# A change to a kernel

A Trainium2 kernel in Tile. Each change is traced through the code before it is run; then its result is given, and at the end why.

## The inputs

The reference program's inputs, by name, type and shape:

~~~text
x: float32 [1, 256, 512]
ctx_2048: float32 [1, 4096, 512]
L0_xattn_wq: float32 [512, 2048]
L0_xattn_wk: float32 [512, 512]
L0_xattn_wv: float32 [512, 512]
L0_xattn_wo: float32 [2048, 512]
L0_xattn_wk_ctx: float32 [512, 512]
L0_xattn_wv_ctx: float32 [512, 512]
L0_xattn_q_norm_w: float32 [128]
L0_xattn_k_norm_w: float32 [128]
L0_attn_W_in: float32 [2320, 512]
L0_attn_conv_w: float32 [1280, 4]
L0_attn_conv_b: float32 [1280]
L0_attn_dt_bias: float32 [16]
L0_attn_A_log: float32 [16]
L0_attn_D: float32 [16]
L0_attn_norm_weight: float32 [1024]
L0_attn_W_out: float32 [512, 1024]
L0_ffn_gate_w: float32 [512, 32]
L0_ffn_wg: float32 [32, 512, 192]
L0_ffn_wu: float32 [32, 512, 192]
L0_ffn_wd: float32 [32, 192, 512]
L0_ffn_sg: float32 [512, 384]
L0_ffn_su: float32 [512, 384]
L0_ffn_sd: float32 [384, 512]
~~~

## The kernel

This version passes the check below. Parts that the changes do not touch are left out, as marked.

~~~python
from contextlib import ExitStack
import numpy as np
import concourse.bass as bass
import concourse.tile as tile
from concourse import mybir
from concourse.ap import dram_disjoint_views
from concourse.masks import make_identity
from concourse._compat import with_exitstack
FP = mybir.dt.float32
U32 = mybir.dt.uint32
I32 = mybir.dt.int32
AF = mybir.ActivationFunctionType
# ... lines 13 to 15 left out
P = 128
L = 256
NT = L // P
DM = 512
KD = DM // P
T = 4096
CK = 512
NC = T // CK
NH = 16
NKV = 4
REP = NH // NKV
HD = 128
HALF = HD // 2
SCALE = 1.0 / float(np.sqrt(HD))
THETA = 10000.0
MASKED = -1.0e30
# ... lines 32 to 45 left out
REST = FE - P
NP = NE // 2
WGU = KD * 2 * FE
# ... lines 49 to 51 left out
ROUNDS = L // P
def rope_tables():
    inv = (1.0 / np.float32(THETA) ** (np.arange(0, HD, 2, dtype=np.float32) / np.float32(HD))).astype(np.float32)
    freqs = np.outer(np.arange(L, dtype=np.float32), inv).astype(np.float32)
    return np.stack([np.cos(freqs), np.sin(freqs)], axis=1).astype(np.float32)
@with_exitstack
def perceiver_layer(ctx: ExitStack, tc: tile.TileContext, a: dict, out: bass.AP):
    nc = tc.nc
    V, S, G, TE = nc.vector, nc.scalar, nc.gpsimd, nc.tensor
    early = ctx.enter_context(tc.tile_pool(name="early", bufs=1))
    const = ctx.enter_context(tc.tile_pool(name="const", bufs=1))
    nw = const.tile([1, 2, HD], FP, name="nw")
    S.dma_start(nw[:, 0, :], a["q_norm_w"].unsqueeze(0))
    S.dma_start(nw[:, 1, :], a["k_norm_w"].unsqueeze(0))
    x_sb = const.tile([P, NT, DM], FP, name="x_sb")
# ... lines 67 to 75 stand in the diff
    V.tensor_tensor(nb[:, 0:1], nb[:, 0:1], nb[:, 1:2], ALU.mult)
    small_scores = const.tile([1, 1], I32, name="small_scores")
    V.tensor_scalar(small_scores, nb[:, 0:1], BOUND / float(np.sqrt(HD)), None, ALU.is_le)
    ident = const.tile([P, P], FP, name="ident")
    make_identity(nc, ident)
    ones = const.tile([P, P], FP, name="ones")
    G.memset(ones, 1.0)
    mhalf = const.tile([P, NH], FP, name="mhalf")
    G.memset(mhalf, -0.5)
    cmask = const.tile([P, P], FP, name="cmask")
    G.memset(cmask, 0.0)
    G.affine_select(out=cmask, in_=cmask, compare_op=ALU.is_ge, fill=MASKED, base=0,
                    pattern=[[-1, P]], channel_multiplier=1)
    upper = const.tile([P, P], FP, name="upper")
    G.memset(upper, 1.0)
    G.affine_select(out=upper, in_=upper, compare_op=ALU.is_ge, fill=0.0, base=0,
                    pattern=[[1, P]], channel_multiplier=-1)
    xg = tc.dram_tile((ROUNDS * NE * P, DM), FP, name="xg")
    ye = tc.dram_tile(((NE + 1) * P, DM), FP, name="ye")
    ye2 = tc.dram_tile(((NE + 1) * P, DM), FP, name="ye2")
    qw_bc = const.tile([P, HD], FP, name="qw_bc")
    S.dma_start(qw_bc, a["q_norm_w"].partition_broadcast(P))
    kw_bc = const.tile([P, HD], FP, name="kw_bc")
    S.dma_start(kw_bc, a["k_norm_w"].partition_broadcast(P))
    kw_col = const.tile([P, 1], FP, name="kw_col")
    S.dma_start(kw_col, a["k_norm_w"].unsqueeze(1))
    def layer(ctx, bounded):
        small = ctx.enter_context(tc.tile_pool(name="small", bufs=4))
        wpool = ctx.enter_context(tc.tile_pool(name="wpool", bufs=6))
        kvp = ctx.enter_context(tc.tile_pool(name="kvp", bufs=2))
        keep = ctx.enter_context(tc.tile_pool(name="keep", bufs=1))
        xn = keep.tile([P, NT, DM], FP, name="xn")
        xT = keep.tile([P, KD, L], FP, name="xT")
        oacc = keep.tile([P, NT, NKV, REP * P], FP, name="oacc")
        lacc = keep.tile([P, NT, NKV, REP * P], FP, name="lacc")
        conv_w = keep.tile([P, XCT, CONV], FP, name="conv_w")
        conv_b = keep.tile([P, XCT], FP, name="conv_b")
        norm_w = keep.tile([P, DIT], FP, name="norm_w")
# ... lines 114 to 119 left out
        def carve(tl, *shapes):
            dims = " ".join(f"d{i}" for i in range(len(tl.shape) - 1))
            tl = tl if len(tl.shape) == 2 else tl.rearrange(f"p {dims} -> p ({dims})")
            out, at = [], 0
            for shape in shapes:
                n = int(np.prod(shape))
                v = tl[:, at:at + n]
                at += n
                if len(shape) == 2:
                    v = v.rearrange("p (a b) -> p a b", b=shape[1])
                elif len(shape) == 3:
                    v = v.rearrange("p (a b c) -> p a b c", b=shape[1], c=shape[2])
                out.append(v)
            assert at <= tl.shape[1]
            return out
        def ring(views):
            state = [0]
            def take():
                state[0] += 1
                return views[(state[0] - 1) % len(views)]
            return take
        def wpiece(src, name):
            n = src.shape[1]
            w = wpool.tile([P, KD, 512], FP, tag="w", name=name)
            nc.sync.dma_start(w[:, :, :n], src.rearrange("(k p) n -> p k n", p=P))
            return w
        def power_half(dst, src, scale, eps, n):
            v = small.tile([P, NH], FP, tag="pv", name="pv")
            V.tensor_scalar(v[:, :n], src, scale, eps, ALU.mult, ALU.add)
            G.tensor_tensor(dst, v[:, :n], mhalf[:, :n], ALU.pow)
        def layernorm(t):
            st = small.tile([P, 6], FP, tag="bn", name="bn")
            V.bn_stats(st, x_sb[:, t, :])
            mv = small.tile([P, 2], FP, tag="mv", name="mv")
            V.bn_aggr(mv, st)
            rs = small.tile([P, 1], FP, tag="rs", name="rs")
            power_half(rs, mv[:, 1:2], 1.0, 1e-5, 1)
            V.tensor_scalar(xn[:, t, :], x_sb[:, t, :], mv[:, 0:1], rs, ALU.subtract, ALU.mult)
        def turn_xn(t, tp):
            for k in range(KD):
                TE.transpose(tp[:, k * P:(k + 1) * P], xn[:, t, k * P:(k + 1) * P], ident)
            V.tensor_copy(xT[:, :, t * P:(t + 1) * P], tp.rearrange("p (k n) -> p k n", k=KD))
        def project(ps, lhs, rhs_of):
            for k in range(KD):
                TE.matmul(ps, lhs(k), rhs_of(k), start=(k == 0), stop=(k == KD - 1))
        actx = ctx.enter_context(ExitStack())
        pool = lambda name, bufs, **kw: actx.enter_context(tc.tile_pool(name=name, bufs=bufs, **kw))
# ... lines 167 to 172 left out
        qT = qp.tile([P, NT, NH, P], FP, tag="qT", name="qT")
        aT = qT
        ctx_tiles = {0: ctx0}
        def load_ctx(c):
            ct = ctxp.tile([P, KD, CK], FP, tag="ctx", name="ctx")
            nc.sync.dma_start(ct, a["ctxT"][:, c * CK:(c + 1) * CK].rearrange("(k p) n -> p k n", p=P))
            ctx_tiles[c] = ct
        wk = wpiece(a["wk"], "wk")
        wq = [wpiece(a["wq"][:, 0:512], "wq0")]
        wv = wpiece(a["wv"], "wv")
        wq += [wpiece(a["wq"][:, j * 512:(j + 1) * 512], f"wq{j}") for j in range(1, 4)]
        load_ctx(1)
        def head_rms(raw, r):
            sq = krp.tile([P, REP, HD], FP, tag="sq", name="sq")
            G.tensor_tensor(sq, raw, raw, ALU.mult)
            ss = small.tile([P, REP], FP, tag="ss", name="ss")
# ... lines 189 to 195 stand in the diff
            kv[c + 1] = (kT, v)
            kns = {}
            def key_piece(i):
                ps = ps_mm.tile([P, 512], FP, tag="mm", name="ps_k")
                project(ps, lambda k: ct[:, k, i * P:(i + 1) * P], lambda k: wkc[:, k, :])
                raw = krp.tile([P, NKV, HD], FP, tag="kraw", name="kraw")
                S.copy(raw, ps.rearrange("p (h d) -> p h d", d=HD))
                r = small.tile([P, REP], FP, tag="r", name="r")
                head_rms(raw, r)
                kn = krp.tile([P, NKV, HD], FP, tag="kn", name="kn")
                G.tensor_tensor(kn, raw, r.unsqueeze(2).to_broadcast([P, NKV, HD]), ALU.mult)
                kns[i] = kn
            def key_transpose(i):
                tp = ps_tp.tile([P, NKV, P], FP, tag="tp", name="kTp")
                kn = kns.pop(i)
                for h in range(NKV):
                    TE.transpose(tp[:, h, :], kn[:, h, :], ident)
                S.activation(kT[:, :, i * P:(i + 1) * P], tp, AF.Copy, scale=kw_col)
# ... lines 214 to 258 stand in the diff
            o = norm_rope(ps.rearrange("p (h d) -> p h d", d=HD), t, tb)
            def turn():
                tp = ps_tp.tile([P, REP, P], FP, tag="tp", name="selfT")
                for h in range(REP):
                    TE.transpose(tp[:, h, :], o[:, h, :], ident)
                S.copy(dst, tp)
            return turn
# ... lines 266 to 290 stand in the diff
            e0, e1 = n * per, min((n + 1) * per, ROUNDS * NE)
            nc.sync.dma_start(xg[e0 * P:e1 * P, :].rearrange("(e p) d -> p e d", p=P),
                              xn[:, 0:1, :].to_broadcast([P, e1 - e0, DM]))
            if n == 0:
                for y in (ye, ye2):
                    nc.sync.dma_start(y[(NE - TAIL) * P:, :].rearrange("(e p) d -> p e d", p=P),
                                      xn[:, 0:1, :].to_broadcast([P, TAIL + 1, DM]))
        S.dma_start(conv_w, a["conv_w"])
        S.dma_start(conv_b, a["conv_b"])
        S.dma_start(norm_w, a["norm_weight"])
        for v, name in ((dt_bias, "dt_bias"), (a_log, "A_log"), (d_bc, "D")):
            S.dma_start(v, a[name].partition_broadcast(P))
        wo = [wpiece(a["wo"][j * 512:(j + 1) * 512, :], f"wo{j}") for j in range(4)]
        w_x0, w_x1 = (wpiece(a["W_inT"][:, c0:c0 + 512], f"w_in{c0}") for c0 in (1024, 1536))
        heads4 = lambda g: slice(g * REP, (g + 1) * REP)
        def keys_of(s, t):
            return t + 1 if s == 0 else CK // P
        def bounded_attention(beside):
            pp = pool("pp", 4)
            bq = small.tile([P, 3], FP, tag="bq", name="bq", bufs=1)
            V.tensor_reduce(bq[:, 0:1], qw_bc, AX.X, ALU.max, apply_absolute_value=True)
            V.tensor_reduce(bq[:, 1:2], kw_bc, AX.X, ALU.max, apply_absolute_value=True)
            shift = bq[:, 2:3]
            V.tensor_scalar(shift, bq[:, 0:1], bq[:, 1:2], -float(np.sqrt(HD)), ALU.mult, ALU.mult)
            V.tensor_scalar(shift, shift, BOUND, None, ALU.add)
            outs = {}
            def scores(s, g, t, i):
                kT, _ = kv[s]
                sc = ps_sc.tile([P, REP * P], FP, tag="sc", name="scT")
                TE.matmul(sc, kT[:, g, i * P:(i + 1) * P], qT[:, t, heads4(g), :].rearrange("p h q -> p (h q)"),
                          start=True, stop=True)
                pr = pp.tile([P, REP * P], FP, tag="pr", name="prT")
                S.activation(pr, sc, AF.Exp, bias=shift, scale=SCALE)
                if s == 0 and i == t:
                    p3 = pr.rearrange("p (h q) -> p h q", q=P)
                    V.tensor_tensor(p3, p3, upper.unsqueeze(1).to_broadcast([P, REP, P]), ALU.mult)
# ... lines 327 to 329 left out
                else:
                    V.tensor_tensor(la, la, pr, ALU.add)
                return pr
            def values(s, g, t, i, pr):
                _, v = kv[s]
                n = keys_of(s, t)
                if i == 0:
                    outs[g, t] = ps_o.tile([P, REP * P], FP, tag="o", name="oT")
                TE.matmul(outs[g, t], v[:, i, g * HD:(g + 1) * HD], pr, start=(i == 0), stop=(i == n - 1))
                if i == n - 1:
                    ov = oacc[:, t, g, :]
                    if s == 0:
                        V.tensor_copy(ov, outs.pop((g, t)))
                    else:
                        V.tensor_tensor(ov, outs.pop((g, t)), ov, ALU.add)
                    if s == NC:
                        ps = ps_sc.tile([P, REP * P], FP, tag="sc", name="ps_l")
                        TE.matmul(ps, ones, lacc[:, t, g, :], start=True, stop=True)
                        rl = lacc[:, t, g, :]
                        V.reciprocal(rl, ps)
                        V.tensor_tensor(aT[:, t, heads4(g), :].rearrange("p h q -> p (h q)"), ov, rl, ALU.mult)
            pending = []
            for s in range(NC + 1):
                if s < NC:
# ... lines 354 to 360 stand in the diff
                        extra.append(lambda: load_ctx(s + 1))
                    extra.append(lambda: clear(s - 1))
                done = 0
                for n, st in enumerate(steps):
                    pending.append((*st, scores(*st)))
                    if len(pending) > 2:
                        values(*pending.pop(0))
                    if s < NC:
                        while done < len(extra) * (n + 1) // len(steps):
                            extra[done]()
                            done += 1
                    elif n > len(steps) // NT + 1:
                        for f in beside():
                            f()
            for p in pending:
                values(*p)
        def general_attention():
            with ExitStack() as gctx:
                stp = gctx.enter_context(tc.tile_pool(name="gstp", bufs=2))
                ps_s2 = gctx.enter_context(tc.tile_pool(name="ps_s2", bufs=1, space=PSUM))
                room = carve(lacc, (2, CK), (2, CK), *[(CK // P, P)] * 3)
                take_pr, take_pt = ring(room[0:2]), ring(room[2:5])
# ... lines 383 to 388 stand in the diff
                            f()
                        clear(s - 1)
                        if s + 1 < NC:
                            load_ctx(s + 1)
                    kT, v = kv[s]
                    st = {k: stp.tile([P, NU], FP, tag=k, name=f"g{k}") for k in ("m", "neg", "l", "corr", "sum")}
                    stats[s] = st
                    for t in range(NT):
                        nk = keys_of(s, t)
                        width = nk * P
                        for hp in range(NH // 2):
                            i0 = t * NH + hp * 2
                            cols = slice(i0, i0 + 2)
                            g = hp * 2 // REP
                            sc = ps_s2.tile([P, 2, CK], FP, tag="sc2", name="sc")
                            for j in range(2):
                                TE.matmul(sc[:, j, :width], qT[:, t, hp * 2 + j, :], kT[:, g, :width],
                                          start=True, stop=True)
                            if s == 0:
                                V.tensor_tensor(sc[:, :, width - P:width], sc[:, :, width - P:width],
                                                cmask.unsqueeze(1).to_broadcast([P, 2, P]), ALU.add)
                                V.tensor_reduce(st["m"][:, cols], sc[:, :, :width], AX.X, ALU.max)
                            else:
                                mx = small.tile([P, 2], FP, tag="mx", name="mx")
                                V.tensor_reduce(mx, sc[:, :, :width], AX.X, ALU.max)
                                V.tensor_tensor(st["m"][:, cols], stats[s - 1]["m"][:, cols], mx, ALU.max)
                            V.tensor_scalar(st["neg"][:, cols], st["m"][:, cols], -SCALE, None, ALU.mult)
# ... lines 416 to 420 left out
                            if s > 0:
                                d = small.tile([P, 2], FP, tag="d", name="d")
                                V.tensor_tensor(d, stats[s - 1]["m"][:, cols], st["m"][:, cols], ALU.subtract)
                                S.activation(st["corr"][:, cols], d, AF.Exp, scale=SCALE)
                            pts = []
                            for j in range(2):
                                tp = ps_tp.tile([P, CK // P, P], FP, tag="tp", name="pT")
# ... lines 428 to 430 left out
                                (V.tensor_copy if j == 0 else S.copy)(pt[:, :nk, :], tp[:, :nk, :])
                                pts.append(pt)
                            pv = ps_mm.tile([P, 2, HD], FP, tag="mm", name="pv")
                            for j in range(2):
                                for i in range(nk):
                                    TE.matmul(pv[:, j, :], pts[j][:, i, :], v[:, i, g * HD:(g + 1) * HD],
# ... lines 437 to 439 left out
                            else:
                                for j in range(2):
                                    oj = o_sb[:, t, hp * 2 + j, :]
                                    V.scalar_tensor_tensor(oj, oj, st["corr"][:, i0 + j:i0 + j + 1], pv[:, j, :],
                                                           ALU.mult, ALU.add)
                    if s == 0:
                        V.tensor_copy(st["l"], st["sum"])
                    else:
                        V.tensor_tensor(st["l"], stats[s - 1]["l"], st["corr"], ALU.mult)
                        V.tensor_tensor(st["l"], st["l"], st["sum"], ALU.add)
                rl = stp.tile([P, NU], FP, tag="corr", name="grl")
                V.reciprocal(rl, stats[NC]["l"])
                for t in range(NT):
                    for hq in range(NH // 4):
                        i0 = t * NH + hq * 4
                        ov = o_sb[:, t, hq * 4:hq * 4 + 4, :]
                        V.tensor_tensor(ov, ov, rl[:, i0:i0 + 4].unsqueeze(2).to_broadcast([P, 4, HD]), ALU.mult)
# ... lines 457 to 459 left out
                        S.copy(aT[:, t, hq * 4:hq * 4 + 4, :], tp)
        ps_o = pool("ps_oT", 2, space=PSUM) if bounded else None
        m = {}
        banks = ring([(ps_mm, "mm")])
# ... lines 464 to 466 left out
        def mamba_memory():
            m["lm"], = carve(ctxp.tile([P, KD, CK], FP, tag="ctx", name="lm"), (SH, P))
            m["w_bcd"] = ctxp.tile([P, KD, CK], FP, tag="ctx", name="w_bcd")
            nc.sync.dma_start(m["w_bcd"][:, :, 0:272], a["W_inT"][:, 2048:2320].rearrange("(k p) n -> p k n", p=P))
            m["ru"] = ring([krp.tile([P, REP, HD], FP, tag="sq", name="ru") for _ in range(2)])
            off = [krp.tile([P, REP, HD], FP, tag="kn", name="off") for _ in range(2)]
            m["off"] = ring([o.rearrange("p h d -> p (h d)") for o in off])
            gu = krp.tile([P, REP, HD], FP, tag="kraw", name="gu")
            m["sh"] = krp.tile([P, REP, HD], FP, tag="kraw", name="sh").rearrange("p h d -> p (h d)")
            for t, (tag, shape) in enumerate((("kT", [P, NKV, CK]), ("v", [P, CK // P, NKV * HD]))):
                tl = kvp.tile(shape, FP, tag=tag, name=f"xc{t}")
                names = ("vdt", "nab", "u", "z", "z2", "ser", "dt", "dA", "acs", "tot", "decay", "e1")
                m["xc", t], *sm = carve(tl, (XCT, P), *[(SH,)] * len(names))
                m.update({(n, t): v for n, v in zip(names, sm)})
                m["gu", t] = gu[:, t, :]
                m["kv", t] = tl
            m["xraw"], = carve(lacc[:, 0], (XCT, P + CONV - 1))
            m["zs"] = wvc.rearrange("p (t k) n -> p t (k n)", t=NT)
            m["xt"] = wkc.rearrange("p (t k) n -> p t (k n)", t=NT)
            m["xdt"] = ctx0.rearrange("p (t k) n -> p t (k n)", t=NT)
            m["xdd"], m["s0"], m["y", 0], m["yT", 0] = carve(qT, (DI,), (DI,), (DI,), (DIT, P))
            m["y", 1], m["yT", 1] = carve(qT, (DI,), (DIT, P))
            G.memset(m["xraw"][:, :, 0:CONV - 1], 0.0)
            S.activation(ea, a_log, AF.Exp)
        heads = lambda ap: ap.rearrange("p (h e) -> p h e", e=SP)
        tok = lambda t: slice(t * P, (t + 1) * P)
        def project_out(t):
            def piece(j):
                if j == 0:
                    m["ps_o", t] = bank("ps_o")
                for h in range(4 * j, 4 * j + 4):
                    TE.matmul(m["ps_o", t], aT[:, t, h, :], wo[j][:, h % 4, :], start=(h == 0), stop=(h == NH - 1))
                if j == 3:
                    V.tensor_tensor(x_sb[:, t, :], m["ps_o", t], x_sb[:, t, :], ALU.add)
                    layernorm(t)
            return [lambda j=j: piece(j) for j in range(4)]
        def steps_of(t):
            vdt, nab, u, z, z2, ser, dt, dA, acs = (m[n, t] for n in ("vdt", "nab", "u", "z", "z2", "ser", "dt", "dA", "acs"))
            def product():
# ... lines 506 to 508 left out
                V.tensor_tensor(vdt, ps[:, 0:SH], dt_bias, ALU.add)
# ... lines 510 to 512 left out
            def series():
                V.tensor_scalar(z, u, 2.0, None, ALU.add)
# ... lines 515 to 518 left out
                for d in (13, 11, 9, 7, 5, 3):
                    V.scalar_tensor_tensor(ser, ser, 1.0 / d, z2, ALU.add, ALU.mult)
                V.scalar_tensor_tensor(ser, ser, 1.0, z, ALU.add, ALU.mult)
                V.tensor_scalar(vdt, vdt, 0.0, None, ALU.max)
                V.scalar_tensor_tensor(dt, ser, 2.0, vdt, ALU.mult, ALU.add)
                V.scalar_tensor_tensor(dA, dt, -1.0, ea, ALU.mult, ALU.mult)
            def sums():
# ... lines 526 to 530 left out
                if t == 0:
                    V.tensor_tensor(m["decay", 0], ps[:, SH:2 * SH], acs, ALU.subtract)
# ... lines 533 to 536 left out
        def decays(t):
            def piece(q):
                ru = m["ru"]()
                dA = m["dA", t]
                G.tensor_tensor(ru, upper.unsqueeze(1).to_broadcast([P, 4, P]),
                                dA[:, q * 4:q * 4 + 4].unsqueeze(2).to_broadcast([P, 4, P]), ALU.mult)
# ... lines 543 to 545 left out
                for h in range(4):
                    hh = q * 4 + h
                    V.tensor_scalar(lm[:, hh, :], pb[:, h * P:(h + 1) * P], m["acs", t][:, hh:hh + 1], 0.0,
                                    ALU.subtract, ALU.min)
                S.activation(lm[:, q * 4:q * 4 + 4, :], lm[:, q * 4:q * 4 + 4, :], AF.Exp)
            return [lambda q=q: piece(q) for q in range(4)]
        def channels(t):
            xc, xraw = m["xc", t], m["xraw"]
            def piece(ct):
                w, c0 = ((w_x0, ct * P) if ct < 4 else (w_x1, (ct - 4) * P) if ct < 8 else (m["w_bcd"], (ct - 8) * P))
                ps = bank("ps_xbc")[:, 0:P]
                project(ps, lambda k: w[:, k, c0:c0 + P], lambda k: xT[:, k, tok(t)])
                xb = xraw[:, ct, :]
                y = xc[:, ct, :]
                S.copy(xb[:, CONV - 1:], ps)
                S.activation(y, ps, AF.Identity, bias=conv_b[:, ct:ct + 1], scale=conv_w[:, ct, CONV - 1:CONV])
                for j in range(CONV - 1):
                    w = conv_w[:, ct, j:j + 1]
                    if ct % 4 == 3:
                        tap = small.tile([P, P], FP, tag="tap", name="tap", bufs=3)
                        S.activation(tap, xb[:, j:j + P], AF.Copy, scale=w)
                        G.tensor_tensor(y, y, tap, ALU.add)
                    else:
                        V.scalar_tensor_tensor(y, xb[:, j:j + P], w, y, ALU.mult, ALU.add)
            def active():
                S.activation(xc, xc, AF.Silu)
                if t + 1 < NT:
                    G.tensor_copy(xraw[:, :, 0:CONV - 1], xraw[:, :, P:P + CONV - 1])
            return [lambda ct=ct: piece(ct) for ct in range(XCT)], active
        def gates(t):
            def piece(j):
                ps = bank("ps_z")
# ... lines 578 to 580 left out
        def tokens_back(t):
            xc, xt, xdt = m["xc", t], m["xt"][:, t, :], m["xdt"][:, t, :]
            def piece(q):
# ... lines 584 to 586 left out
                cols = slice(q * 512, (q + 1) * 512)
                S.copy(xt[:, cols], tp)
                V.tensor_tensor(heads(xdt[:, cols]), heads(xt[:, cols]),
                                m["dt", t][:, q * 8:q * 8 + 8].unsqueeze(2).to_broadcast([P, 8, SP]), ALU.mult)
            return [lambda q=q: piece(q) for q in range(2)]
        def mixing(t):
            def piece():
# ... lines 594 to 596 left out
                for q in range(4):
                    lq = m["lm"][:, q * 4:q * 4 + 4, :]
                    (V if q % 2 else G).tensor_tensor(lq, lq, m["gu", t].unsqueeze(1).to_broadcast([P, 4, P]), ALU.mult)
            return piece
        def within(t):
            def piece(j):
                m["py", t, j] = py = ps_o.tile([P, REP * P], FP, tag="o", name="ps_yd")
# ... lines 604 to 607 left out
        def state():
# ... lines 609 to 612 left out
            for j in range(2):
                cols = slice(j * 512, (j + 1) * 512)
                G.tensor_tensor(heads(m["xdd"][:, cols]), heads(m["xdt"][:, 0, cols]),
                                m["decay", 0][:, j * 8:j * 8 + 8].unsqueeze(2).to_broadcast([P, 8, SP]), ALU.mult)
                ps = bank("ps_s0")
                TE.matmul(ps, b0, m["xdd"][:, cols], start=True, stop=True)
                S.copy(m["s0"][:, cols], ps)
        def carried(t):
            def piece(j):
                cols = slice(j * 512, (j + 1) * 512)
                po = bank("ps_off")
                TE.matmul(po, m["xc", t][:, XCT - 1, :], m["s0"][:, cols], start=True, stop=True)
                m["off", t, j] = off = m["off"]()
                V.tensor_tensor(heads(off), heads(po),
                                m["e1", t][:, j * 8:j * 8 + 8].unsqueeze(2).to_broadcast([P, 8, SP]), ALU.mult)
            return [lambda j=j: piece(j) for j in range(2)]
        def assemble(t):
            y, zs = m["y", t], m["zs"][:, t, :]
            for j in range(2):
                cols = slice(j * 512, (j + 1) * 512)
                G.tensor_tensor(heads(y[:, cols]), heads(m["xt"][:, t, cols]),
                                d_bc[:, j * 8:j * 8 + 8].unsqueeze(2).to_broadcast([P, 8, SP]), ALU.mult)
                if t > 0:
                    G.tensor_tensor(y[:, cols], y[:, cols], m["off", t, j], ALU.add)
            for j in range(2):
                cols = slice(j * 512, (j + 1) * 512)
                V.tensor_tensor(y[:, cols], m["py", t, j], y[:, cols], ALU.add)
                V.tensor_tensor(y[:, cols], y[:, cols], zs[:, cols], ALU.mult)
            ss = small.tile([P, 1], FP, tag="ssy", name="ssy")
            S.activation(m["xdt"][:, t, :], y, AF.Square, accum_out=ss)
            m["ry", t] = ry = small.tile([P, 1], FP, tag="ry", name="ry")
            power_half(ry, ss, 1.0 / DI, 1e-5, 1)
        def turn_y(t):
            y, yT = m["y", t], m["yT", t]
            for q in range(2):
# ... lines 648 to 650 left out
                V.tensor_tensor(yT[:, q * 4:q * 4 + 4, :], tp.rearrange("p (i n) -> p i n", n=P),
                                norm_w[:, q * 4:q * 4 + 4].unsqueeze(2).to_broadcast([P, 4, P]), ALU.mult)
        def mamba_out(t):
# ... lines 654 to 656 left out
            V.scalar_tensor_tensor(x_sb[:, t, :], ps, m["ry", t], x_sb[:, t, :], ALU.mult, ALU.add)
            layernorm(t)
        def routing_memory():
            r = carve(lacc[:, 1], (P,), (P,), (NE,), (NT, NE), (NT, NE), (NT, NE), (NT, NE), (NT, NE), (NT, 8), (NT, 8),
                      (NT, TOPK), (NT, TOPK), (NT,), (NT * TOPK, NE), (FT, L))
            names = ("iota", "before", "first", "gate", "ev", "mask", "rank", "dst", "m8", "idx", "rowf", "w8", "den", "hot", "act")
            m.update(zip(names, r))
            m["hot"] = m["hot"].rearrange("p (t k) e -> p t k e", t=NT)
            G.iota(m["iota"], pattern=[[1, P]], base=0, channel_multiplier=0, allow_small_or_imprecise_dtypes=True)
            V.tensor_scalar(m["first"], m["iota"][:, 0:NE], float(P), None, ALU.mult)
            V.tensor_tensor(m["before"], upper, ident, ALU.subtract)
        def route(t):
# ... lines 669 to 674 left out
            V.tensor_tensor(ev, ev, sc, ALU.add)
            S.activation(sc, sc, AF.Exp)
            S.activation(ev, ev, AF.Exp)
            V.tensor_scalar(ev, ev, 1.0, None, ALU.add)
# ... lines 679 to 683 left out
            V.tensor_tensor(m["hot"][:, t], m["iota"][:, 0:NE].unsqueeze(1).to_broadcast([P, TOPK, NE]),
                            m["idx"][:, t, 0:TOPK].unsqueeze(2).to_broadcast([P, TOPK, NE]), ALU.is_equal)
            V.tensor_reduce(m["mask"][:, t, :], m["hot"][:, t].rearrange("p k e -> p e k"), AX.X, ALU.add)
        def scatter(t):
            for k in range(TOPK):
                G.indirect_dma_start(
                    out=xg_rows[t * TOPK + k], in_=xn[:, t, :], in_offset=None,
                    out_offset=bass.IndirectOffsetOnAxis(ap=row[:, t, k:k + 1], axis=0))
        def rows_of(t):
# ... lines 693 to 698 left out
            V.tensor_scalar(dst, rank, float(P), float((NE - 1) * P), ALU.is_ge, ALU.mult)
            V.tensor_tensor(dst, dst, rank, ALU.add)
            V.tensor_tensor(dst, dst, m["first"], ALU.add)
            V.tensor_tensor(hot, hot, dst.unsqueeze(1).to_broadcast([P, TOPK, NE]), ALU.mult)
            V.tensor_reduce(m["rowf"][:, t, :], hot, AX.X, ALU.add)
# ... lines 704 to 708 left out
        def shares():
# ... lines 710 to 714 left out
            V.tensor_reduce(m["den"], m["m8"][:, :, 0:TOPK], AX.X, ALU.add)
            V.tensor_scalar(m["den"], m["den"], 1e-20, None, ALU.add)
            V.reciprocal(m["den"], m["den"])
            V.tensor_tensor(m["w8"], m["m8"][:, :, 0:TOPK], m["den"].unsqueeze(2).to_broadcast([P, NT, TOPK]), ALU.mult)
        def shared_hidden(t):
# ... lines 720 to 726 left out
            def turn():
                tp = bank("ps_sh")[:, 0:FSH].rearrange("p (j n) -> p j n", n=P)
                for j in range(FT):
                    TE.transpose(tp[:, j, :], m["sh"][:, j * P:(j + 1) * P], ident)
                S.copy(m["act"][:, :, tok(t)], tp)
            return product, turn
        def shared_down(t):
# ... lines 734 to 736 left out
            V.tensor_tensor(x_sb[:, t, :], ps, x_sb[:, t, :], ALU.add)
# ... lines 738 to 742 left out
        def load_into(*tiles):
            for tl in tiles:
                slots.append(carve(tl, (WGU,))[0])
                load_piece(len(slots) - 1)
        run = lambda fs: [f() for f in fs]
# ... lines 748 to 759 left out
        if bounded:
            bounded_attention(beside)
            banks = ring([(ps_mm, "mm"), (ps_sc, "sc"), (ps_mm, "mm"), (ps_sc, "sc"), (ps_tp, "tp"), (ps_sc, "sc")])
# ... lines 763 to 765 left out
        for fs in plan:
            run(fs)
        out1 = project_out(1)
        product, series, sums = steps_of(1)
        chans, silu = zip(*(channels(t) for t in range(NT)))
# ... lines 771 to 779 left out
        sgu, = carve(oacc, (KD, 2, FSH))
        nc.sync.dma_start(sgu, a["sgu"].rearrange("(k p) b n -> p k b n", p=P))
        sd, gw = carve(kv[NC][0], (FT, DM), (KD, NE))
# ... lines 783 to 812 left out
        product, turn = shared_hidden(0)
# ... lines 814 to 816 left out
        load_into(wvc, wkc, ctx0)
        load_into(*w_out)
        pick, = carve(m["kv", 1], (NT * HEAD, P))
        pick = pick.rearrange("p (t e) r -> p t e r", t=NT)
        picked, = carve(m["kv", 0], (KD, HEAD, P))
        turn()
        shared_down(0)
        route(1)
        product, turn = shared_hidden(1)
# ... lines 826 to 831 left out
        turn()
        shared_down(1)
        actx.close()
        def gather(src, rows, t, *rings):
            got = []
            for k in range(TOPK):
                pool, tag = rings[k % len(rings)]
                yk = pool.tile([P, DM], FP, tag=tag, name="yk")
                G.indirect_dma_start(out=yk, out_offset=None, in_=src,
                                     in_offset=bass.IndirectOffsetOnAxis(ap=rows[:, t, k:k + 1], axis=0))
                got.append(yk)
            return got
        def add(got, t):
            for k, yk in enumerate(got):
                V.scalar_tensor_tensor(x_sb[:, t, :], yk, m["w8"][:, t, k:k + 1], x_sb[:, t, :], ALU.mult, ALU.add)
        class Rounds:
            def __init__(self, ctx, weights):
                pool = lambda name, bufs, **kw: ctx.enter_context(tc.tile_pool(name=name, bufs=bufs, **kw))
# ... lines 850 to 859 left out
            def turn(self, n):
                for i in range(2):
                    tp = self.ps_x.tile([P, KD, P], FP, tag="x", name="xgTp")
                    src = self.rows.pop((n, i))
                    for k in range(KD):
                        TE.transpose(tp[:, k, :], src[:, k * P:(k + 1) * P], ident)
                    self.xgT[n, i] = self.e4.tile([P, KD, P], FP, tag="xgT", name="xgT")
                    V.tensor_copy(self.xgT[n, i], tp)
            def gate_up(self, n):
                hid = self.hid[n] = self.e2.tile([P, 2 * FE], FP, tag="hid", name="hid")
                for i in range(2):
                    ps = self.ps_gu.tile([P, 2 * FE], FP, tag="gu", name="ps_egu")
                    xT = self.xgT.pop((n, i))
                    w = self.weights[3 * n + i].rearrange("p (k n) -> p k n", k=KD)
# ... lines 874 to 879 left out
            def turn_hidden(self, n):
                tp = self.ps_t.tile([P, 3, P], FP, tag="t", name="hidTp")
                h = self.hid.pop(n)
# ... lines 883 to 885 left out
                S.copy(self.hidT[n], tp)
            def spread_hidden(self, n, by):
                h = self.hid.pop(n)
# ... lines 889 to 893 left out
                S.copy(hs[:, 0:2, :], whole)
                for i in range(2):
                    TE.matmul(rest[:, i, :], h[:, 2 * P:3 * P], by[i], start=True, stop=True)
                for i in range(2):
                    half = slice(i * REST, (i + 1) * REST)
                    V.tensor_copy(hs[half, 2, :], rest[half, i, :])
            def down_into(self, n, total, first, last):
                wd = self.weights[3 * n + 2].rearrange("p (j n) -> p j n", j=3)
                h = self.hidT.pop(n)
# ... lines 903 to 906 left out
            def down(self, n, to):
                wd = self.weights[3 * n + 2].rearrange("p (j n) -> p j n", j=3)
                h = self.hidT.pop(n)
# ... lines 910 to 912 left out
                for i in range(2):
                    half = slice(i * REST, (i + 1) * REST)
                    TE.matmul(ps[i], h[half, 2, :], wd[half, 2, :], start=False, stop=True)
                for i in range(2):
                    y = self.e4.tile([P, DM], FP, tag="y", name="y_sb")
                    S.copy(y, ps[i])
                    r0 = (2 * n + i) * P
                    nc.scalar.dma_start(to[r0:r0 + P, :], y)
        with ExitStack() as rctx:
            main = Rounds(rctx, slots_of)
            yp = rctx.enter_context(tc.tile_pool(name="yp", bufs=3))
            load_into(yp.tile([P, WGU], FP, tag="wp", name="wp", bufs=1), sgu[:, 0:2], sgu[:, 2:4], sd)
            for k in range(KD):
# ... lines 926 to 929 left out
                (S.copy if k % 2 else V.tensor_copy)(picked[:, k], ps.rearrange("p (e r) -> p e r", r=P))
# ... lines 931 to 933 left out
            V.tensor_scalar(idx[:, :, 0:TOPK], idx[:, :, 0:TOPK], float(NE - TAIL), float(NE * P), ALU.is_ge, ALU.mult)
            V.tensor_tensor(rowf, rowf, idx[:, :, 0:TOPK], ALU.add)
            V.tensor_scalar(rowf, rowf, float(NE * P), None, ALU.min)
            V.tensor_copy(row_y, rowf)
            spread, = carve(m["kv", 0], (TAIL, L))
            def weights_back():
                V.tensor_tensor(sc, sc, mask, ALU.mult)
                V.tensor_tensor(sc, sc, m["den"].unsqueeze(2).to_broadcast([P, NT, NE]), ALU.mult)
# ... lines 942 to 952 left out
            for n in range(NP):
# ... lines 954 to 956 left out
                if n == LAST + 1:
                    add(got, 0)
                    got = gather(ye, row_y, 1, r_y, r_x, r_y, r_x, r_x, r_k)
                if n == LAST + 2:
                    add(got, 1)
                if FIRST <= n + 2 < NP:
                    main.fetch(n + 2)
                if FIRST <= n + 1 < NP:
                    main.turn(n + 1)
# ... lines 966 to 984 left out
            def finish(t):
                V.tensor_tensor(x_sb[:, t, :], total[t], x_sb[:, t, :], ALU.add)
# ... lines 987 to 992 left out
            with arms.Else():
# ... lines 994 to 996 left out
                for n in range(NP):
# ... lines 998 to 1001 left out
                    main.turn(n)
# ... lines 1003 to 1005 left out
                rowf = small.tile([P, NT, TOPK], FP, tag="rf", name="again_rowf", bufs=1)
                row2f = small.tile([P, NT, TOPK], FP, tag="r2f", name="row2f", bufs=1)
                row2 = small.tile([P, NT, TOPK], U32, tag="r2", name="row2", bufs=1)
                V.tensor_copy(rowf, row)
                V.tensor_scalar(row2f, rowf, float(NE * P), float(2 * NE * P), ALU.is_lt, ALU.mult)
                V.tensor_tensor(row2f, row2f, rowf, ALU.add)
                V.tensor_scalar(row2f, row2f, float(-NE * P), float(NE * P), ALU.add, ALU.min)
                V.tensor_copy(row2, row2f)
                for t in range(NT):
                    add(gather(ye2, row2, t, (main.e4, "xg")), t)
# ... lines 1016 to 1023 left out
def expert_pairs(wg, wu, wd):
    gu = np.concatenate([wg, wu], axis=2).reshape(NP, 2, KD, P, 2 * FE).transpose(0, 1, 3, 2, 4)
# ... lines 1026 to 1028 left out
    down = np.concatenate([first, rest], axis=2)
    return np.ascontiguousarray(np.concatenate([gu.reshape(NP, 2, P, WGU), down.reshape(NP, 1, P, WGU)], axis=1))
def host_layout(i):
    c = np.ascontiguousarray
    f = {k: np.asarray(v) for k, v in i.items()}
    xa, ma, fa = "L0_xattn_", "L0_attn_", "L0_ffn_"
    d = {
        "x": c(f["x"][0]),
        "ctxT": c(f["ctx_2048"][0].T),
        "rope": rope_tables(),
        "W_inT": c(f[ma + "W_in"].T),
        "W_outT": c(f[ma + "W_out"].T),
        "conv_w": c(f[ma + "conv_w"].reshape(XCT, P, CONV).transpose(1, 0, 2)),
        "conv_b": c(f[ma + "conv_b"].reshape(XCT, P).T),
        "norm_weight": c(f[ma + "norm_weight"].reshape(DIT, P).T),
        "sgu": c(np.stack([f[fa + "sg"], f[fa + "su"]], axis=1)),
        "pairs": expert_pairs(f[fa + "wg"], f[fa + "wu"], f[fa + "wd"]),
    }
    d.update({k: c(f[xa + k]) for k in ("wq", "wk", "wv", "wo", "wk_ctx", "wv_ctx", "q_norm_w", "k_norm_w")})
    d.update({k: c(f[ma + k]) for k in ("dt_bias", "A_log", "D")})
    d.update({k: c(f[fa + k]) for k in ("gate_w", "sd")})
    return d
def kernel(**inputs):
    import concourse.bacc as bacc
    from concourse.bass_utils import run_bass_kernel_spmd
    arrays = {f"in_{k}_dram": v for k, v in host_layout(inputs).items()}
    nc = bacc.Bacc("TRN2", target_bir_lowering=False, num_devices=1)
    aps = {k[3:-5]: nc.dram_tensor(k, v.shape, mybir.dt.from_np(v.dtype), kind="ExternalInput").ap()
           for k, v in arrays.items()}
    out = nc.dram_tensor("out_0_dram", (L, DM), FP, kind="ExternalOutput").ap()
    with tile.TileContext(nc) as tc:
# ... lines 1060 to 1062 left out
~~~

## The check

Each version is built for the chip and then run in the instruction-level simulator with its race detector on. The run must end, and the outputs must be finite and agree with the reference within bounds. A version can fail by a data race, a semaphore race, a deadlock, NaN or inf, wrong values, a read of memory that it has not written, or a refusal by the build. The simulator fills memory that was never written with NaN and refuses most reads of bytes that still belong to an earlier tile. Tile gives a tile its slot at its first write; tiles of one tag take their slots in the order in which the code first writes them, while other ready work may be reordered; a deadlock over slots is found when the kernel is built. The race detector takes semaphore waits and drains, with what follows from them, as order. Queue order serves between TensorE's matmuls and transposes, except in the row-tile case below; on another engine it does not order a compute instruction's write after an earlier compute instruction's read, whatever the distance. It also counts as data races, when nothing orders them, two engines on one PSUM bank and 32-partition quadrant, reads included; two matmuls from different row tiles of one tiling mode into one bank and quadrant; and two Pool instructions in which different Q7 cores both read or both write the same 16 partitions, the cores being counted from each operand's start partition. A wait on an engine's compute instruction covers its earlier compute instructions. Most reads of SBUF or PSUM bytes last written under another tensor's name are refused, padding included.

## Change 1, to the kernel above

~~~diff
--- before.py
+++ after.py
@@ -67,9 +67,15 @@
     wkc = early.tile([P, KD, 512], FP, name="wkc")
     wvc = early.tile([P, KD, 512], FP, name="wvc")
     ctx0 = early.tile([P, KD, CK], FP, name="ctx0")
+    def load_ctx0(i, n):
+        cols = slice(i * P, (i + n) * P)
+        nc.sync.dma_start(ctx0[:, :, cols], a["ctxT"][:, cols].rearrange("(k p) n -> p k n", p=P))
+    load_ctx0(0, 1)
+    for k in range(KD):
+        nc.sync.dma_start(wkc[:, k, :], a["wk_ctx"][k * P:(k + 1) * P, :])
+    load_ctx0(1, 1)
     nc.sync.dma_start(x_sb, a["x"].rearrange("(t p) d -> p t d", p=P))
-    nc.sync.dma_start(wkc, a["wk_ctx"].rearrange("(k p) n -> p k n", p=P))
-    nc.sync.dma_start(ctx0, a["ctxT"][:, 0:CK].rearrange("(k p) n -> p k n", p=P))
+    load_ctx0(2, 2)
     nc.sync.dma_start(wvc, a["wv_ctx"].rearrange("(k p) n -> p k n", p=P))
     nb = const.tile([1, 2], FP, name="nb")
     V.tensor_reduce(nb, nw, AX.X, ALU.max, apply_absolute_value=True)
@@ -189,7 +195,7 @@
             V.tensor_reduce(ss, sq, AX.X, ALU.add)
             power_half(r, ss, 1.0 / HD, 1e-6, REP)
         kv = {}
-        def context_steps(c):
+        def context_pieces(c):
             ct = ctx_tiles.pop(c)
             kT = kvp.tile([P, NKV, CK], FP, tag="kT", name="kT")
             v = kvp.tile([P, CK // P, NKV * HD], FP, tag="v", name="v")
@@ -214,45 +220,44 @@
             def value_piece(i):
                 ps = ps_mm.tile([P, 512], FP, tag="mm", name="ps_v")
                 project(ps, lambda k: ct[:, k, i * P:(i + 1) * P], lambda k: wvc[:, k, :])
-                V.tensor_copy(v[:, i, :], ps)
-            steps = []
-            for i in range(CK // P):
-                steps += [lambda i=i: key_piece(i), lambda i=i: value_piece(i), lambda i=i: key_transpose(i)]
-            return steps
-        rope, tab_q, tab_k = carve(oacc, (NT, 2, HALF), (4, NT, HALF), (4, NT, HALF))
+                (S.copy if c == 0 else V.tensor_copy)(v[:, i, :], ps)
+            return [[lambda i=i, f=f: f(i) for i in range(CK // P)] for f in (key_piece, value_piece, key_transpose)]
+        def context_steps(c):
+            return [f for fs in zip(*context_pieces(c)) for f in fs]
+        rope, tab_q, tab_k = carve(oacc, (NT, 2, HALF), (2, NT, HD), (2, NT, HD))
         S.dma_start(rope, a["rope"].rearrange("(t p) c h -> p t c h", p=P))
         room = carve(lacc, *[(REP, HD)] * 8)
-        take_qn, take_ro, take_ru = ring(room[0:2]), ring(room[2:6]), ring(room[6:8])
-        for tb, w in ((tab_q, qw_bc), (tab_k, kw_bc)):
-            for i, (cs, half) in enumerate(((0, 0), (1, 1), (0, 1), (1, 0))):
-                wb = w[:, half * HALF:(half + 1) * HALF].unsqueeze(1).to_broadcast([P, NT, HALF])
-                G.tensor_tensor(tb[:, i], rope[:, :, cs, :], wb, ALU.mult)
+        take_ro, take_ru = ring(room[0:5]), ring(room[5:8])
+        def rope_table(tb, w):
+            half = lambda i: slice(i * HALF, (i + 1) * HALF)
+            wb = [w[:, half(i)].unsqueeze(1).to_broadcast([P, NT, HALF]) for i in range(2)]
+            for i in range(2):
+                V.tensor_tensor(tb[:, 0, :, half(i)], rope[:, :, 0, :], wb[i], ALU.mult)
+                V.scalar_tensor_tensor(tb[:, 1, :, half(i)], rope[:, :, 1, :], 2.0 * i - 1.0, wb[1 - i], ALU.mult, ALU.mult)
         def norm_rope(ps, t, tb):
             raw = krp.tile([P, REP, HD], FP, tag="kraw", name="raw")
             S.copy(raw, ps)
             r = small.tile([P, REP], FP, tag="r", name="r")
             head_rms(raw, r)
-            qn = take_qn()
-            V.tensor_tensor(qn, raw, r.unsqueeze(2).to_broadcast([P, REP, HD]), ALU.mult)
-            q1, q2 = qn[:, :, 0:HALF], qn[:, :, HALF:HD]
-            c1, s2, c2, s1 = (tb[:, i, t, :].unsqueeze(1).to_broadcast([P, REP, HALF]) for i in range(4))
+            cs, sn = (tb[:, i, t, :].unsqueeze(1).to_broadcast([P, REP, HD]) for i in range(2))
             o, u = take_ro(), take_ru()
-            V.tensor_tensor(o[:, :, 0:HALF], q1, c1, ALU.mult)
-            G.tensor_tensor(u[:, :, 0:HALF], q2, s2, ALU.mult)
-            V.tensor_tensor(o[:, :, HALF:HD], q2, c2, ALU.mult)
-            G.tensor_tensor(u[:, :, HALF:HD], q1, s1, ALU.mult)
-            V.tensor_tensor(o[:, :, 0:HALF], o[:, :, 0:HALF], u[:, :, 0:HALF], ALU.subtract)
-            V.tensor_tensor(o[:, :, HALF:HD], o[:, :, HALF:HD], u[:, :, HALF:HD], ALU.add)
+            V.tensor_tensor(o, raw, cs, ALU.mult)
+            V.tensor_tensor(u[:, :, 0:HALF], raw[:, :, HALF:HD], sn[:, :, 0:HALF], ALU.mult)
+            V.tensor_tensor(u[:, :, HALF:HD], raw[:, :, 0:HALF], sn[:, :, HALF:HD], ALU.mult)
+            V.tensor_tensor(o, o, u, ALU.add)
+            G.tensor_tensor(o, o, r.unsqueeze(2).to_broadcast([P, REP, HD]), ALU.mult)
             return o
         kT0 = kvp.tile([P, NKV, CK], FP, tag="kT", name="kT0")
         v0 = kvp.tile([P, CK // P, NKV * HD], FP, tag="v", name="v0")
         kv[0] = (kT0, v0)
-        extra = context_steps(0)
-        extra.pop(0)()
-        extra.pop(0)()
+        ctx_k, ctx_v, ctx_t = context_pieces(0)
+        for i in range(3):
+            ctx_k[i]()
         for t in range(NT):
             layernorm(t)
             turn_xn(t, ps_sc.tile([P, 512], FP, tag="sc", name="lnT"))
+        rope_table(tab_k, kw_bc)
+        rope_table(tab_q, qw_bc)
         def self_block(t, w, tb, dst):
             ps = ps_mm.tile([P, 512], FP, tag="mm", name="ps_self")
             project(ps, lambda k: xT[:, k, t * P:(t + 1) * P], lambda k: w[:, k, :])
@@ -266,25 +271,22 @@
         def self_value(t):
             ps = ps_mm.tile([P, 512], FP, tag="mm", name="ps_v0")
             project(ps, lambda k: xT[:, k, t * P:(t + 1) * P], lambda k: wv[:, k, :])
-            V.tensor_copy(v0[:, t, :], ps)
-        work = [lambda t=t: self_block(t, wk, tab_k, kT0[:, :, t * P:(t + 1) * P]) for t in range(NT)]
-        work += [lambda t=t: self_value(t) for t in range(NT)]
-        work += [lambda j=j, t=t: self_block(t, wq[j], tab_q, qT[:, t, REP * j:REP * (j + 1), :])
-                 for j in range(4) for t in range(NT)]
-        late = []
-        for f in work:
-            late.append(f())
-            if extra:
-                extra.pop(0)()
-            if len(late) > 2:
-                turn = late.pop(0)
+            S.copy(v0[:, t, :], ps)
+        k_of = lambda t: self_block(t, wk, tab_k, kT0[:, :, t * P:(t + 1) * P])
+        q_of = lambda j, t: self_block(t, wq[j], tab_q, qT[:, t, REP * j:REP * (j + 1), :])
+        q = [[lambda j=j, t=t: q_of(j, t) for t in range(NT)] for j in range(4)]
+        turns = ctx_t[0:3]
+        def last_key():
+            ctx_k[3]()
+            return ctx_t[3]
+        for f in (ctx_v[0], lambda: k_of(0), lambda: k_of(1), last_key, *q[0], ctx_v[1], lambda: self_value(0), *q[1],
+                  lambda: self_value(1), *q[2], ctx_v[2], *q[3], ctx_v[3]):
+            turns.append(f())
+            while len(turns) > 2:
+                turn = turns.pop(0)
                 if turn:
                     turn()
-        for f in extra:
-            f()
-        for turn in late:
-            if turn:
-                turn()
+        turns = [turn for turn in turns if turn]
         G.memset(xn[:, 0, :], 0.0)
         def clear(n):
             per = -(-ROUNDS * NE // (NC - 1))
@@ -354,7 +356,7 @@
                     steps = [(s, g, t, i) for g in range(NKV) for t in range(NT) for i in range(keys_of(s, t))]
                 else:
                     steps = [(s, g, t, i) for t in range(NT) for g in range(NKV) for i in range(keys_of(s, t))]
-                extra = []
+                extra = [lambda: None] + turns if s == 0 else []
                 if 0 < s < NC:
                     extra = context_steps(s)
                     if s + 1 < NC:
@@ -383,6 +385,8 @@
                 o_sb = oacc.rearrange("p t g (h d) -> p t (g h) d", d=HD)
                 NU = NT * NH
                 stats = {}
+                for turn in turns:
+                    turn()
                 for s in range(NC + 1):
                     if 0 < s < NC:
                         for f in context_steps(s):
~~~

### Trace

1. The diff, hunk by hunk.
 - Early loads: `ctx0` now arrives by three DMAs (columns 0-127, 128-255, 256-511) and `wkc` by four, one per k. `x_sb` moves between them.
 - `context_steps` is split into `context_pieces` (three lists) plus a zip. The value evacuation for c == 0 moves to ScalarE.
 - `tab_q`, `tab_k` are re-carved from `oacc` as (2, NT, HD) tables. The rings in `lacc` become five `ro` and three `ru` views.
 - `norm_rope` multiplies by the tables first and by `r` last, on Pool. `qn` is gone.
 - The prologue runs three key pieces, then the layernorms, then the tables.
 - The work loop uses a `turns` list and leaves the remainder unrun.
 - The bounded arm places the remainder in `extra` at s == 0. The general arm runs it before its loop.

2. Early loads. `load_ctx0(0,1)`, `(1,1)` and `(2,2)` cover columns 0:128, 128:256 and 256:512, all 512 exactly. `wkc[:, k, :]` for k = 0..3 takes rows k*128..k*128+127, which matches the former "(k p) n -> p k n". Every byte is written under the same tile name before key piece 0 reads it, and Tile puts the waits on those DMAs. This closes.

3. Tables. In `oacc` (4096 elements per partition) `rope` takes 256 and each table takes 2*2*128 = 512, so 1280 in all. For i=0, `tb[:,1,:,0:64]` = sin * -1 * w[64:128]. For i=1, `tb[:,1,:,64:128]` = sin * +1 * w[0:64].
 - In `norm_rope`, `u` low = raw high * sn low = -q2 w2 sin, and `u` high = q1 w1 sin. Then `o` = q1 w1 cos - q2 w2 sin, and q2 w2 cos + q1 w1 sin.
 - The factor `r` is per row and head, so multiplying last commutes. All operands are in SBUF, legal for VectorE and Pool, and start at partition 0. The values are right.

4. Do three key pieces before any transpose lock the `kn` slots? The line that sets the bufs of `krp` is left out. Later code holds two `kn` tiles (`off`), so two slots is likely.
 - With two, the third `kn` write waits for `key_transpose(0)`. That transpose needs kn 0 and a `tp` slot, nothing from kn 2. It is written after `ctx_v[0]`, before `k_of(0)` asks for another `kraw`.
 - Other ready work may pass the waiting multiply, so no cycle is seen. This closes as far as the printed lines show.

5. The work loop, by hand. `value_piece` and `self_value` return None; `self_block` returns its `turn`; `last_key` returns `ctx_t[3]`. It starts with [t0, t1, t2].
 - After `ctx_v[0]`: four entries, t0 and t1 run, leaving [t2, None].
 - After `k_of(0)`: t2 runs, [None, k0]. After `k_of(1)`: [k0, k1]. After `last_key`: k0 runs, [k1, t3].
 - Middle: q00 runs k1; q01 runs t3; `ctx_v[1]` runs q00; `self_value(0)` runs q01, leaving [None, None].
 - q10 and q11 drop the Nones, [q10, q11]. `self_value(1)` runs q10, [q11, None]; q20 runs q11, [None, q20]; q21 gives [q20, q21].
 - `ctx_v[2]` runs q20, [q21, None]; q30 runs q21, [None, q30]; q31 gives [q30, q31]; `ctx_v[3]` runs q30, [q31, None].
 The filter leaves one turn: q31, whose destination is `qT[:, 1, 12:16, :]`.

6. Ring use: ten `take_ro` calls over five views. k0, k1, q00, q01, q10 take 0..4; q11, q20, q21, q30, q31 take 0..4 again. Each reuse is written after the earlier view's turn: view 0 is reused at q11, and k0 ran at `last_key`. Within the loop this closes. The view of q31 is room[4], which is `lacc` elements 2048..2559, the same bytes as `lacc[:, 1, 0, :]`.

7. When does q31 run in the bounded arm? `extra = [lambda: None] + turns`, so its length is 2. At s == 0, `keys_of` is t+1, so each g has three steps and `steps` has 12.
 - The test is `done < len(extra) * (n + 1) // len(steps)`, or 2(n+1)//12. It is 0 for n = 0..4, 1 at n = 5 (the empty lambda), and 2 only at n = 11.
 - In each trip `pending.append((*st, scores(*st)))` stands before that loop. The q31 turn is therefore written after the scores of step 11.

8. Who reads `qT[:, 1, 12:16, :]` before that? Step 9 is (0,3,0,0), step 10 is (0,3,1,0), step 11 is (0,3,1,1).
 - Steps 10 and 11 issue `TE.matmul(sc, kT[:, g, ...], qT[:, t, heads4(g), :]...)` with t = 1, g = 3, and `heads4(3)` is slice(12, 16).
 - That is exactly q31's destination. Its only printed earlier writer candidates are the other q turns, whose j or t differ. `aT` is the same tile, but its writes come at s == NC.
 - Could the scheduler bring the copy forward? Tile takes dependencies from the traced order. Here the read comes first, so `S.copy(dst, tp)` becomes a write after a read and is held behind the matmul. The tile already has a slot from the other heads, so no slot wait helps.
 The matmul reads 512 elements per partition that nothing has written.

9. A second loss on the same path: step 1, (0,0,1,0), reaches the accumulator `la`. Its definition is in lines left out, but `lacc[:, t, g, :]` is what s == NC sums, so with t=1, g=0 it would cover room[4] before q31 transposes it. The general arm is different: it runs the turns before its loop, which closes there.

10. Remaining places. `S.copy` of `ps_v` and `ps_v0` is a ScalarE PSUM read, which the Trainium skill's PSUM page allows. Tile's bank tracking orders it after the matmul. The Pool multiply on `o` is SBUF only, as that page's bar on GpSimd in PSUM requires.

11. Weighing. The loads, tables and ring close, and the `kn` slots show no cycle. The deferred q31 turn is certain on every schedule of the bounded arm: the step 10 scores precede the write of the very query heads they use. The forecast is a read of never-written memory in `qT`. The bytes lost in `lacc` come behind it in rank.

Verdict before the run: it reads memory that it has not written, or goes out of bounds (chance of passing: 5 in 100).

### Result

The version read memory that it had not written, or went out of bounds.

~~~text
RuntimeError: Attempt to read data for sbuf tensor qT_171 (id: 37) accessed memory that's uninitialized
~~~

## Trying a fix

Steps 7 and 8 found it. The tensor of the message, `qT_171`, is `qT`; the uninitialized bytes are heads 12 to 15 at t = 1. Step 9's `lacc` overlap sets the tighter limit, so the remaining turn must precede the scores of step 1, not only step 10.

~~~diff
--- before.py
+++ after.py
@@ -357,5 +357,5 @@
                 else:
                     steps = [(s, g, t, i) for t in range(NT) for g in range(NKV) for i in range(keys_of(s, t))]
-                extra = [lambda: None] + turns if s == 0 else []
+                extra = []
                 if 0 < s < NC:
                     extra = context_steps(s)
@@ -366,4 +366,7 @@
                 for n, st in enumerate(steps):
                     pending.append((*st, scores(*st)))
+                    if s == 0 and n == 0:
+                        for turn in turns:
+                            turn()
                     if len(pending) > 2:
                         values(*pending.pop(0))
~~~

The turn now stands after the scores of (0,0,0,0), which read heads 0 to 3 at t = 0 and likely touch only `lacc[:, 0, 0, :]`. It reads room[4] before (0,0,1,0) can overwrite it and fills heads 12 to 15 well before step 10. It still runs once in each arm and is still deferred into attention. Slot demand does not grow. The remaining risk is a race or wrong value elsewhere that the early stop hid. Chance of passing: 88 in 100.

The patched version passed the check.

The run confirms that the transpose of `q_of(3, 1)`, written after the first scores, closes the missing write; nothing ran on a chip. The patch cures the fault and gives up only the later place of that one transpose inside s == 0. That step 1 overwrites its source is a guess at the left-out definition of `la`, and this run does not test it. The message names only the tensor, so heads 12 to 15 at t = 1 come from the code.

## Why change 1 failed

The rule that decides the case is that a read must follow its write in the traced order: Tile takes dependencies from that order, so a later-written copy waits behind an earlier-written read. The order of the two comes from the code; the message reports only the uninitialized read of `qT`. Before the change, `for turn in late:` ran every remaining turn before either arm began. By the code a chip would score those heads from stale bytes (not run).

The trace in hindsight. The forecast was right. Steps 7 and 8 decided it, and both hold. Step 4 rested on the left-out bufs of `krp`, and step 9 on the left-out definition of `la`.

The result settles the missing write of `qT`. It does not show step 9's loss of room[4] under the t = 1, g = 0 sum, which stays likely. The patched version does not have that fault, since its turn is written before the scores of step 1. The failing version was built and reached the simulator, so its three early key pieces cause no slot deadlock, as step 4 held.

To carry over. When a deferred write is spread over a later loop by an integer share such as `len(extra) * (n + 1) // len(steps)`, compute the trip at which it runs and compare it with the first trip that reads its destination, and with the first that overwrites its source.
